# Residual pre-norm graph layer with max aggregation over first 25 neighbours

A Trainium2 kernel in raw Bass, and a series of changes to it. Each change is traced through the code, then its result is given.

For each of 8 batches the sync queue loads `x`, the transposed adjacency and `xT`; GpSimd makes the non-edge flags, the normalisation factors and the low half of `h16`, and later adds `xT_in` to `act_out` and stores the sum. The Tensor engine numbers every node's edges by matmuls, gathers neighbour features with one-hot matmuls into `gathered[0]` and `gathered[1]`, and runs the transposes and the dense layer through `dense_ps`. The Scalar engine turns PSUM counts into `valid` and `code`, builds `h32` and evacuates `dense_ps`, while the Vector engine makes the one-hots and keeps the running maximum in `agg`. Eight slots per source block are static, 64 per batch, and a dynamic `tail` handles nodes that need more, up to 25. Order across engines comes from counting semaphores, most of whose thresholds grow with the batch index.

## The reference

~~~python
import numpy as np
import jax
import jax.numpy as jnp
def _softmax(x, axis=-1):
    return jax.nn.softmax(x, axis=axis)
def _gelu(x):
    return jax.nn.gelu(x, approximate=True)
def _silu(x):
    return jax.nn.silu(x)
def _sigmoid(x):
    return jax.nn.sigmoid(x)
def _layernorm(x, axis=-1, eps=1e-05):
    m = jnp.mean(x, axis=axis, keepdims=True)
    v = jnp.var(x, axis=axis, keepdims=True)
    return (x - m) / jnp.sqrt(v + eps)
def _scatter_add(tgt, idx, src, axis=0):
    return tgt.at[idx].add(src)
def _segment_sum(src, seg, n):
    return jax.ops.segment_sum(src, seg, n)
kernel_name = 'mk_adj_preln_d1_adj_r2_a41190'
def setup_inputs(seed: int=0):
    np.random.seed(seed)
    _w = jnp.asarray
    def _rec_inputs():
        import jax
        import jax.numpy as jnp
        _gk = jax.random.key(seed)
        x = -0.0005146 + 1 * jax.random.normal(jax.random.fold_in(_gk, 1), (8, 1024, 128), jnp.float32)
        _a = jax.random.bernoulli(jax.random.fold_in(_gk, 2), 0.015625, (8, 1024, 1024))
        adj = _a.astype(jnp.int32)
        return (x, adj)
    x, adj = _rec_inputs()
    def _L0_gnn_setup():
        import jax, jax.numpy as jnp
        import numpy as np
        B, N, C, OUT, S = (4, 1024, 128, 128, 25)
        DENSITY = 0.008
        key = jax.random.key(seed)
        kA, kX, kW = jax.random.split(key, 3)
        A = jax.random.bernoulli(kA, DENSITY, (B, N, N)).astype(jnp.int32)
        X = jax.random.normal(kX, (B, N, C), dtype=jnp.float32)
        W = jax.random.normal(kW, (2 * C, OUT), dtype=jnp.float32) * np.float32(1.0 / np.sqrt(2 * C))
        b = jnp.zeros((OUT,), dtype=jnp.float32)
        return {'A': A, 'X': X, 'W': W, 'b': b}
    _L0_gnn_all = _L0_gnn_setup()
    _L0_gnn_in = {k: v for k, v in _L0_gnn_all.items() if k in ('W', 'b')}
    del _L0_gnn_all
    return {'x': x, 'adj': adj, 'L0_gnn_W': _L0_gnn_in['W'], 'L0_gnn_b': _L0_gnn_in['b']}
def reference(x, adj, L0_gnn_W, L0_gnn_b):
    import jax
    import jax.numpy as jnp
    def _L0_gnn_ref(A, X, W, b):
        import jax, jax.numpy as jnp
        import numpy as np
        B, N, C, OUT, S = (4, 1024, 128, 128, 25)
        DENSITY = 0.008
        mask = A != 0
        neg_inf = jnp.float32(-jnp.inf)
        pri = -jnp.arange(N, dtype=jnp.float32)
        scores = jnp.where(mask, pri, neg_inf)
        vals, idx = jax.lax.top_k(scores, S)
        valid = vals > neg_inf
        feats = jax.vmap(lambda x, i: x[i])(X, idx)
        feats = jnp.where(valid[..., None], feats, neg_inf)
        agg = feats.max(axis=2)
        degree = mask.sum(axis=-1)
        agg = jnp.where((degree <= S)[..., None], jnp.maximum(agg, 0.0), agg)
        h = jnp.concatenate([X, agg], axis=-1)
        out = jax.nn.relu(jnp.einsum('bnf,fo->bno', h, W) + b)
        return out
    h = jnp.maximum(_layernorm(x, axis=-1), 0.0)
    x = x + _L0_gnn_ref(adj, h, L0_gnn_W, L0_gnn_b)
    return x
_drawn_inputs = setup_inputs
def setup_inputs(seed=0):
    import zlib
    import numpy as np
    out = dict(_drawn_inputs(seed))
    spreads = {'L0_gnn_b': (0.0, 0.1)}
    factors = {}
    for name, (base, spread) in spreads.items():
        noise = np.random.default_rng([zlib.crc32(name.encode()), seed]).standard_normal(out[name].shape)
        drawn = base * np.exp(spread * noise) if base else spread * noise
        out[name] = jnp.asarray(drawn.astype(out[name].dtype))
    for name, factor in factors.items():
        out[name] = (out[name] * factor).astype(out[name].dtype)
    return out
~~~

## The kernel

This version passes the check below.

~~~python
from contextlib import ExitStack
import concourse.bass as bass
from concourse import mybir
F32 = mybir.dt.float32
F16 = mybir.dt.float16
I32 = mybir.dt.int32
ALU = mybir.AluOpType
ACT = mybir.ActivationFunctionType
P = 128
LIMIT = 25
EPS = 1e-5
SCALE = 4096.0
STATIC = 8
EDGE = 1050
MARK = 512
CODE_AT = MARK // 2
LOOKAHEAD = 3
ONEHOTS = 4
WIDTH = 512
def adj_preln_kernel(nc, x, xT, adjT, W, b, outT):
    B, N, C = x.shape
    K = N // P
    H = N // WIDTH
    PREP = H * K
    SLOTS = K * STATIC
    SPREAD = SLOTS // PREP
    ctx = ExitStack()
    with ctx:
        def sb(name, shape, dt):
            return ctx.enter_context(nc.sbuf_tensor(name, shape, dt))
        def sem(name):
            return ctx.enter_context(nc.semaphore(name))
        adj_in = sb("adj_in", [P, K, N], I32)
        nonedge = sb("nonedge", [P, K, N], F16)
        valid = sb("valid", [P, 2, WIDTH], F16)
        code = sb("code", [P, 2, K, N], F16)
        onehot = sb("onehot", [P, ONEHOTS, N], F16)
        tail_onehot = sb("tail_onehot", [P, N], F16)
        x_in = sb("x_in", [P, K, C], F32)
        stats = sb("stats", [P, K, 6], F32)
        mv = sb("mv", [P, K, 2], F32)
        var_eps = sb("var_eps", [P, K], F32)
        rstd = sb("rstd", [P, K], F32)
        rstd_s = sb("rstd_s", [P, K], F32)
        mean_neg = sb("mean_neg", [P, K], F32)
        shift = sb("shift", [P, K], F32)
        h32 = sb("h32", [P, K, C], F32)
        h16 = sb("h16", [P, 2, 2, K, C], F16)
        hT = sb("hT", [P, N], F32)
        agg = sb("agg", [P, N], F32)
        xT_in = sb("xT_in", [P, N], F32)
        act_out = sb("act_out", [P, N], F32)
        out_sb = sb("out_sb", [P, N], F32)
        over = sb("over", [P, 2], F32)
        over_sum = sb("over_sum", [P, 1], F32)
        over_int = sb("over_int", [P, 1], I32)
        over_junk = sb("over_junk", [P, WIDTH], F16)
        tail_last = sb("tail_last", [1, 2, K], I32)
        w_in = sb("w_in", [P, 2, C], F32)
        w_sb = sb("w_sb", [P, 2, C], F32)
        b_sb = sb("b_sb", [P, 1], F32)
        count_here = sb("count_here", [P, P], F16)
        count_rest = sb("count_rest", [P, P], F16)
        number = sb("number", [P, P], F16)
        ident = sb("ident", [P, P], F16)
        pick_row = sb("pick_row", [P, K, P], F16)
        iota_i = sb("iota_i", [P, K], I32)
        iota_s = sb("iota_s", [P, LIMIT + 1], I32)
        iota_f = sb("iota_f", [P, K], F32)
        valid_bias = sb("valid_bias", [P, K], F32)
        code_bias = sb("code_bias", [P, 1], F32)
        over_bias = sb("over_bias", [P, 1], F32)
        slot_code = sb("slot_code", [P, LIMIT + 1], F32)
        minus_half = sb("minus_half", [P, K], F32)
        gathered = [ctx.enter_context(nc.psum_tensor(f"gathered{i}", [P, N], F32)) for i in range(2)]
        ordinal_ps = ctx.enter_context(nc.psum_tensor("ordinal_ps", [P, WIDTH], F32))
        number_ps = ctx.enter_context(nc.psum_tensor("number_ps", [P, WIDTH], F32))
        degree_ps = ctx.enter_context(nc.psum_tensor("degree_ps", [P, WIDTH], F32))
        dense_ps = ctx.enter_context(nc.psum_tensor("dense_ps", [P, WIDTH], F32))
        adj_loaded = [sem(f"adj_loaded{k}") for k in range(K)]
        x_loaded = sem("x_loaded")
        xT_loaded = sem("xT_loaded")
        w_loaded = sem("w_loaded")
        const_set = sem("const_set")
        const_ready = sem("const_ready")
        bias_ready = sem("bias_ready")
        w_ready = sem("w_ready")
        nonedge_ready = sem("nonedge_ready")
        ordinal_ready = sem("ordinal_ready")
        valid_ready = sem("valid_ready")
        number_ready = sem("number_ready")
        code_ready = sem("code_ready")
        over_ready = sem("over_ready")
        over_summed = sem("over_summed")
        over_converted = sem("over_converted")
        tail_loaded = sem("tail_loaded")
        onehot_ready = sem("onehot_ready")
        gather_ready = sem("gather_ready")
        max_done = sem("max_done")
        tail_onehot_ready = sem("tail_onehot_ready")
        tail_gather_ready = sem("tail_gather_ready")
        tail_max_done = sem("tail_max_done")
        agg_done = sem("agg_done")
        stats_part = sem("stats_part")
        stats_ready = sem("stats_ready")
        pool_step = sem("pool_step")
        norm_ready = sem("norm_ready")
        h32_ready = sem("h32_ready")
        hi_ready = sem("hi_ready")
        lo_ready = sem("lo_ready")
        dense_ready = sem("dense_ready")
        dense_read = sem("dense_read")
        added = sem("added")
        stored = sem("stored")
        passed = {name: sem(f"{name}_passed") for name in ("pool", "dve", "pe")}
        def hold(eng, name, semaphore, value):
            eng.wait_ge(semaphore, value)
            eng.sem_inc(passed[name], 1)
        block = ctx.enter_context(nc.Block())
        @block.sync
        def _(sp):
            for part in range(2):
                sp.dma_start(w_in[:, part, :], W[part * C:(part + 1) * C, :]).then_inc(w_loaded, 16)
            sp.dma_start(b_sb[:, :], b.rearrange("(o u) -> o u", u=1)).then_inc(w_loaded, 16)
            def load(nb, first):
                if not first:
                    sp.wait_ge(hi_ready, nb)
                    sp.wait_ge(stats_ready, nb)
                sp.dma_start(x_in[:, :, :], x[nb].rearrange("(k p) c -> p k c", p=P)).then_inc(x_loaded, 16)
                for k in range(K):
                    if not first:
                        sp.wait_ge(nonedge_ready, K * (nb - 1) + k + 1)
                    sp.dma_start(adj_in[:, k, :], adjT[nb, k * P:(k + 1) * P, :]).then_inc(adj_loaded[k], 16)
            def load_xT(nb, first):
                if not first:
                    sp.wait_ge(added, nb + 1)
                sp.dma_start(xT_in[:, :], xT[nb]).then_inc(xT_loaded, 16)
            load(0, True)
            load_xT(0, True)
            load(1, False)
            with sp.Fori(2, B) as nb:
                load(nb, False)
                load_xT(nb - 1, False)
            load_xT(B - 1, False)
        @block.gpsimd
        def _(pool):
            pool.sem_inc(added, 1)
            n_set = 0
            for t, v in ((count_here, 1.0), (count_rest, 1.0), (number, 1.0), (ident, 0.0), (pick_row, 0.0),
                         (minus_half, -0.5), (over_bias, P / 2 - STATIC)):
                pool.memset(t[:] if len(t.shape) == 2 else t[:, :, :], v).then_inc(const_set, 1)
                n_set += 1
            pool.iota(iota_i[:, :], [[P, K]], base=0, channel_multiplier=1).then_inc(const_set, 1)
            pool.iota(iota_s[:, :], [[1, LIMIT + 1]], base=0, channel_multiplier=0).then_inc(const_set, 1)
            n_set += 2
            pool.wait_ge(const_set, n_set)
            for t, sign, base in ((count_here, 1, 0), (number, 1, 0), (count_rest, -1, -1)):
                pool.affine_select(out=t[:, :], in_=t[:, :], compare_op=ALU.is_ge, fill=0.0, base=base,
                                   pattern=[[sign, P]], channel_multiplier=-sign).then_inc(const_set, 1)
            pool.tensor_copy(iota_f[:, :], iota_i[:, :]).then_inc(const_set, 1)
            pool.tensor_copy(slot_code[:, :], iota_s[:, :]).then_inc(const_set, 1)
            n_set += 5
            pool.wait_ge(const_set, n_set)
            for t, diagonal in ((count_here, 1.0 - EDGE), (count_rest, float(EDGE)), (number, 1.0 + MARK),
                                (ident, 1.0)):
                pool.affine_select(out=t[:, :], in_=t[:, :], compare_op=ALU.not_equal, fill=diagonal, base=0,
                                   pattern=[[-1, P]], channel_multiplier=1).then_inc(const_ready, 1)
            for k in range(K):
                pool.memset(pick_row[:, k, k:k + 1], 1.0).then_inc(const_ready, 1)
            pool.tensor_scalar(valid_bias[:, :], iota_f[:, :], -1.0, LIMIT - 0.5, ALU.mult, ALU.add).then_inc(bias_ready, 1)
            pool.tensor_scalar(code_bias[:, :], iota_f[:, 0:1], 0.5, 0.5, ALU.mult, ALU.add).then_inc(bias_ready, 1)
            def nonedges(nb, ks):
                for k in ks:
                    hold(pool, "pool", adj_loaded[k], 16 * (nb + 1))
                    if not (isinstance(nb, int) and nb == 0):
                        hold(pool, "pool", ordinal_ready, PREP * (nb - 1) + min(PREP, (H - 1) * K + k + 2))
                    pool.tensor_scalar(nonedge[:, k, :], adj_in[:, k, :], 0.0, None, ALU.is_equal).then_inc(nonedge_ready, 1)
            def norm(nb):
                hold(pool, "pool", stats_ready, nb + 1)
                if not (isinstance(nb, int) and nb == 0):
                    hold(pool, "pool", h32_ready, nb)
                pool.tensor_scalar(var_eps[:, :], mv[:, :, 1], EPS, None, ALU.add).then_inc(pool_step, 1)
                pool.tensor_scalar(mean_neg[:, :], mv[:, :, 0], -1.0, None, ALU.mult).then_inc(pool_step, 1)
                hold(pool, "pool", pool_step, 4 * nb + 2)
                pool.tensor_tensor(rstd[:, :], var_eps[:, :], minus_half[:, :], ALU.pow).then_inc(pool_step, 1)
                hold(pool, "pool", pool_step, 4 * nb + 3)
                pool.tensor_scalar(rstd_s[:, :], rstd[:, :], SCALE, None, ALU.mult).then_inc(pool_step, 1)
                hold(pool, "pool", pool_step, 4 * nb + 4)
                pool.tensor_tensor(shift[:, :], mean_neg[:, :], rstd_s[:, :], ALU.mult).then_inc(norm_ready, 1)
            def low_part(nb, par):
                pool.wait_ge(hi_ready, nb + 1)
                pool.tensor_tensor(h16[:, par, 1, :, :], h32[:, :, :], h16[:, par, 0, :, :], ALU.subtract).then_inc(lo_ready, 1)
            def tail_counts(nb, par):
                hold(pool, "pool", over_ready, H * (nb + 1))
                pool.tensor_tensor(over_sum[0:K, :], over[0:K, 0:1], over[0:K, 1:2], ALU.add).then_inc(over_summed, 1)
                hold(pool, "pool", over_summed, nb + 1)
                if not (isinstance(nb, int) and nb == 0):
                    hold(pool, "pool", tail_loaded, 16 * nb)
                pool.tensor_copy(over_int[0:K, :], over_sum[0:K, :]).then_inc(over_converted, 1)
                hold(pool, "pool", over_converted, nb + 1)
                pool.dma_start(tail_last[0:1, par, :], over_int[0:K, :]).then_inc(tail_loaded, 16)
            def finish(b):
                pool.wait_ge(dense_read, 4 * b + 5)
                pool.wait_ge(xT_loaded, 16 * (b + 1))
                if not (isinstance(b, int) and b == 0):
                    pool.wait_ge(stored, 16 * b)
                pool.tensor_tensor(out_sb[:, :], act_out[:, :], xT_in[:, :], ALU.add).then_inc(added, 1)
                pool.wait_ge(added, b + 2)
                pool.dma_start(outT[b], out_sb[:, :]).then_inc(stored, 16)
            nonedges(0, range(K))
            norm(0)
            low_part(0, 0)
            tail_counts(0, 0)
            nonedges(1, range(K // 2))
            with pool.Fori(1, B - 1) as nb:
                par = nb & 1
                nonedges(nb, range(K // 2, K))
                norm(nb)
                low_part(nb, par)
                nonedges(nb + 1, range(K // 2))
                tail_counts(nb, par)
                finish(nb - 1)
            nonedges(B - 1, range(K // 2, K))
            norm(B - 1)
            low_part(B - 1, (B - 1) & 1)
            tail_counts(B - 1, (B - 1) & 1)
            finish(B - 2)
            finish(B - 1)
            pool.wait_ge(stored, 16 * B)
        @block.scalar
        def _(act):
            act.sem_inc(dense_read, 1)
            act.wait_ge(bias_ready, 2)
            act.wait_ge(const_set, 7)
            def edges(nb, p):
                half, k = divmod(p, K)
                act.wait_ge(ordinal_ready, PREP * nb + p + 1)
                if not (isinstance(nb, int) and nb == 0 and p < 2):
                    act.wait_ge(number_ready, PREP * nb + p - 1)
                act.activation(valid[:, p % 2, :], ordinal_ps[:, :], ACT.Sign,
                               bias=valid_bias[:, k:k + 1]).then_inc(valid_ready, 1)
            def codes(nb, par, p):
                half, k = divmod(p, K)
                act.wait_ge(number_ready, PREP * nb + p + 1)
                if p == 0 and not (isinstance(nb, int) and nb < 2):
                    act.wait_ge(agg_done, nb - 1)
                act.activation(code[:, par, k, half * WIDTH:(half + 1) * WIDTH], number_ps[:, :], ACT.Identity,
                               bias=code_bias[:, :], scale=0.5).then_inc(code_ready, 1)
                if k == K - 1:
                    if not (isinstance(nb, int) and nb == 0):
                        act.wait_ge(over_summed, nb)
                    if half:
                        act.wait_ge(over_ready, H * nb + half)
                    act.activation(over_junk[0:K, :], degree_ps[0:K, :], ACT.Relu, bias=over_bias[0:K, :], scale=0.5,
                                   accum_out=over[0:K, half:half + 1]).then_inc(over_ready, 1)
            def make_h(nb, par):
                act.wait_ge(x_loaded, 16 * (nb + 1))
                act.wait_ge(norm_ready, nb + 1)
                if not (isinstance(nb, int) and nb == 0):
                    act.wait_ge(lo_ready, nb)
                for k in range(K):
                    last = act.activation(h32[:, k, :], x_in[:, k, :], ACT.Relu, bias=shift[:, k:k + 1],
                                          scale=rstd_s[:, k:k + 1])
                last.then_inc(h32_ready, 1)
                act.wait_ge(h32_ready, nb + 1)
                act.activation(h16[:, par, 0, :, :], h32[:, :, :], ACT.Copy).then_inc(hi_ready, 1)
            def copy_hT(b, half):
                act.wait_ge(dense_ready, 4 * b + half + 1)
                act.activation(hT[:, half * WIDTH:(half + 1) * WIDTH], dense_ps[:, :], ACT.Copy).then_inc(dense_read, 1)
            def relu_out(b, half):
                act.wait_ge(dense_ready, 4 * b + 3 + half)
                if half == 0:
                    act.wait_ge(added, b + 1)
                act.activation(act_out[:, half * WIDTH:(half + 1) * WIDTH], dense_ps[:, :], ACT.Relu,
                               bias=b_sb[:, :]).then_inc(dense_read, 1)
            def body(b, par_next, last):
                for p in range(PREP):
                    if not last:
                        edges(b + 1, p)
                        codes(b + 1, par_next, p)
                    if p == 3 or p == 5:
                        copy_hT(b, (p - 3) // 2)
                    if p == 11 and not last:
                        make_h(b + 1, par_next)
                for half in range(H):
                    relu_out(b, half)
            for p in range(PREP):
                edges(0, p)
                codes(0, 0, p)
            make_h(0, 0)
            act.wait_ge(w_loaded, 48)
            with act.Fori(0, B - 1) as b:
                body(b, (b + 1) & 1, False)
            body(B - 1, 0, True)
        @block.vector
        def _(dve):
            dve.wait_ge(w_loaded, 48)
            dve.tensor_scalar(w_sb[:, :, :], w_in[:, :, :], 1.0 / SCALE, None, ALU.mult).then_inc(w_ready, 1)
            def stats_of(nb, k):
                if k == 0:
                    dve.wait_ge(x_loaded, 16 * (nb + 1))
                dve.bn_stats(stats[:, k, :], x_in[:, k, :]).then_inc(stats_part, 1)
            def means_of(nb, k):
                if k == 0:
                    hold(dve, "dve", stats_part, K * (nb + 1))
                    if not (isinstance(nb, int) and nb == 0):
                        hold(dve, "dve", norm_ready, nb)
                last = dve.bn_aggr(mv[:, k, :], stats[:, k, :])
                if k == K - 1:
                    last.then_inc(stats_ready, 1)
            def make_onehot(b, par, n):
                k, s = n // STATIC, n % STATIC + 1
                if n == 0:
                    dve.wait_ge(code_ready, PREP * (b + 1))
                if n > LOOKAHEAD or (n < LOOKAHEAD and not (isinstance(b, int) and b == 0)):
                    dve.wait_ge(gather_ready, SLOTS * b + n + 1 - ONEHOTS)
                dve.tensor_scalar(onehot[:, n % ONEHOTS, :], code[:, par, k, :], float(CODE_AT + s), None,
                                  ALU.is_equal).then_inc(onehot_ready, 1)
            def take_max(b, n):
                dve.wait_ge(gather_ready, SLOTS * b + n + 1)
                if n == 0:
                    dve.tensor_scalar(agg[:, :], gathered[0][:, :], 0.0, None, ALU.max).then_inc(max_done, 1)
                else:
                    dve.wait_ge(max_done, SLOTS * b + n)
                    dve.tensor_tensor(agg[:, :], gathered[n % 2][:, :], agg[:, :], ALU.max).then_inc(max_done, 1)
            def tail(b, par, done):
                hold(dve, "dve", tail_loaded, 16 * (b + 1))
                for k in range(K):
                    over_k = dve.value_load(tail_last[0:1, par, k:k + 1], min_val=0, max_val=N)
                    with dve.If(over_k > 0):
                        with dve.Fori(STATIC + 1, LIMIT + 1) as s:
                            with dve.If(over_k + STATIC + 1 > s):
                                dve.reg_add(done, done, 1)
                                d = dve.snap(done)
                                dve.tensor_scalar(tail_onehot[:, :], code[:, par, k, :], float(CODE_AT),
                                                  slot_code[:, bass.ds(s, 1)], ALU.subtract,
                                                  ALU.is_equal).then_inc(tail_onehot_ready, 1)
                                dve.wait_ge(tail_gather_ready, d)
                                dve.wait_ge(max_done, SLOTS * (b + 1))
                                dve.tensor_tensor(agg[:, :], gathered[0][:, :], agg[:, :], ALU.max).then_inc(tail_max_done, 1)
                                hold(dve, "dve", tail_max_done, d)
            def body(b, par, par_next, last, done):
                for n in range(SLOTS):
                    ahead = n + LOOKAHEAD
                    if ahead < SLOTS:
                        make_onehot(b, par, ahead)
                    elif not last:
                        make_onehot(b + 1, par_next, ahead - SLOTS)
                    take_max(b, n)
                    if not last and 2 * K <= n < 3 * K:
                        stats_of(b + 1, n - 2 * K)
                    if not last and 3 * K <= n < 4 * K:
                        means_of(b + 1, n - 3 * K)
                tail(b, par, done)
                dve.wait_ge(max_done, SLOTS * (b + 1))
                dve.sem_inc(agg_done, 1)
            for k in range(K):
                stats_of(0, k)
            for k in range(K):
                means_of(0, k)
            dve.wait_ge(const_set, 14)
            for n in range(LOOKAHEAD):
                make_onehot(0, 0, n)
            done = dve.alloc_register("tail_slots_done")
            dve.reg_mov(done, 0)
            with dve.Fori(0, B - 1) as b:
                body(b, b & 1, (b + 1) & 1, False, done)
            body(B - 1, (B - 1) & 1, 0, True, done)
        @block.tensor
        def _(pe):
            pe.wait_ge(const_ready, 4 + K)
            def order(nb, p):
                half, k = divmod(p, K)
                cols = slice(half * WIDTH, (half + 1) * WIDTH)
                pe.wait_ge(nonedge_ready, K * nb + k + 1)
                if not (isinstance(nb, int) and nb == 0 and p == 0):
                    pe.wait_ge(valid_ready, PREP * nb + p)
                if k:
                    pe.matmul(ordinal_ps[:, :], count_rest[:, :], nonedge[:, k - 1, cols], start=False, stop=False,
                              skip_group_check=True)
                pe.matmul(ordinal_ps[:, :], count_here[:, :], nonedge[:, k, cols], start=(k == 0), stop=True,
                          skip_group_check=True).then_inc(ordinal_ready, 1)
            def renumber(nb, p):
                half, k = divmod(p, K)
                pe.wait_ge(valid_ready, PREP * nb + p + 1)
                if not (isinstance(nb, int) and nb == 0 and p == 0):
                    pe.wait_ge(code_ready, PREP * nb + p)
                if k == 0 and not (isinstance(nb, int) and nb == 0 and half == 0):
                    pe.wait_ge(over_ready, H * nb + half)
                pe.matmul(degree_ps[:, :], pick_row[:, k, :], valid[:, p % 2, :], start=(k == 0), stop=(k == K - 1),
                          skip_group_check=True)
                pe.matmul(number_ps[:, :], number[:, :], valid[:, p % 2, :], start=True,
                          stop=True).then_inc(number_ready, 1)
            def products(buf, par, k, hot):
                for part in range(2):
                    for half in range(H):
                        cols = slice(half * WIDTH, (half + 1) * WIDTH)
                        last = pe.matmul(buf[:, cols], h16[:, par, part, k, :], hot[:, cols], start=(part == 0),
                                         stop=(part == 1))
                return last
            def gather(b, par, n):
                pe.wait_ge(onehot_ready, SLOTS * b + n + 1)
                if n > 1:
                    pe.wait_ge(max_done, SLOTS * b + n - 1)
                products(gathered[n % 2], par, n // STATIC, onehot[:, n % ONEHOTS, :]).then_inc(gather_ready, 1)
            def transpose_h(b, par, half):
                pe.wait_ge(dense_read, 4 * b + half + 1)
                chunks = WIDTH // P
                for q in range(chunks):
                    for part in range(2):
                        last = pe.matmul(dense_ps[:, q * P:(q + 1) * P], h16[:, par, part, half * chunks + q, :],
                                         ident[:, :], start=(part == 0), stop=(part == 1))
                last.then_inc(dense_ready, 1)
            def dense(b, half):
                cols = slice(half * WIDTH, (half + 1) * WIDTH)
                if half == 0:
                    pe.wait_ge(agg_done, b + 1)
                pe.wait_ge(dense_read, 4 * b + 3 + half)
                pe.matmul(dense_ps[:, :], w_sb[:, 0, :], hT[:, cols], start=True, stop=False)
                pe.matmul(dense_ps[:, :], w_sb[:, 1, :], agg[:, cols], start=False, stop=True).then_inc(dense_ready, 1)
            def tail(b, par, done):
                hold(pe, "pe", tail_loaded, 16 * (b + 1))
                for k in range(K):
                    over_k = pe.value_load(tail_last[0:1, par, k:k + 1], min_val=0, max_val=N)
                    with pe.If(over_k > 0):
                        hold(pe, "pe", max_done, SLOTS * (b + 1))
                        with pe.Fori(STATIC + 1, LIMIT + 1) as s:
                            with pe.If(over_k + STATIC + 1 > s):
                                pe.reg_add(done, done, 1)
                                d = pe.snap(done)
                                pe.wait_ge(tail_onehot_ready, d)
                                products(gathered[0], par, k, tail_onehot).then_inc(tail_gather_ready, 1)
                                hold(pe, "pe", tail_max_done, d)
            def body(b, par, last, done):
                pe.wait_ge(lo_ready, b + 1)
                for n in range(SLOTS):
                    gather(b, par, n)
                    if not last:
                        if n % SPREAD == 0:
                            order(b + 1, n // SPREAD)
                        if n % SPREAD == SPREAD // 2:
                            renumber(b + 1, n // SPREAD)
                    if n == 12 or n == 20:
                        transpose_h(b, par, (n - 12) // 8)
                tail(b, par, done)
                for half in range(H):
                    dense(b, half)
            for p in range(PREP):
                order(0, p)
                renumber(0, p)
            pe.wait_ge(w_ready, 1)
            done = pe.alloc_register("tail_slots_done")
            pe.reg_mov(done, 0)
            with pe.Fori(0, B - 1) as b:
                body(b, b & 1, False, done)
            body(B - 1, (B - 1) & 1, True, done)
def kernel(x, adj, L0_gnn_W, L0_gnn_b):
    import numpy as np
    import concourse.bacc as bacc
    from concourse.bass_utils import run_bass_kernel_spmd
    x = np.asarray(x)
    arrays = {
        "x": np.ascontiguousarray(x),
        "x_by_channel": np.ascontiguousarray(x.transpose(0, 2, 1)),
        "adj_by_source": np.ascontiguousarray(np.asarray(adj).transpose(0, 2, 1)),
        "W": np.ascontiguousarray(L0_gnn_W),
        "b": np.ascontiguousarray(L0_gnn_b),
    }
    nc = bacc.Bacc("TRN2", target_bir_lowering=False, num_devices=1)
    args = [nc.dram_tensor(name, a.shape, mybir.dt.from_np(a.dtype), kind="ExternalInput").ap()
            for name, a in arrays.items()]
    B, N, C = x.shape
    out = nc.dram_tensor("out_by_channel", (B, C, N), F32, kind="ExternalOutput").ap()
    adj_preln_kernel(nc, *args, out)
    r = run_bass_kernel_spmd(nc, [arrays], core_ids=[0])
    return np.ascontiguousarray(r.results[0]["out_by_channel"].transpose(0, 2, 1))
~~~

## The check

Each version is built for the chip and then run in the instruction-level simulator with its race detector on. The run must end, and the outputs must be finite and agree with the reference within bounds. A version can fail by a data race (a PSUM bank conflict among them), a semaphore race, a deadlock, NaN or inf, wrong values, a read of memory that it has not written, or a refusal by the build. The simulator fills memory that was never written with NaN and refuses most reads of bytes that still belong to an earlier tile.

## Change 1, to the kernel above

This one passes the check and is taken as given; a later change starts from it.

~~~diff
--- before.py
+++ after.py
@@ -133,7 +133,7 @@
                     sp.dma_start(adj_in[:, k, :], adjT[nb, k * P:(k + 1) * P, :]).then_inc(adj_loaded[k], 16)
             def load_xT(nb, first):
                 if not first:
-                    sp.wait_ge(added, nb + 1)
+                    sp.wait_ge(added, nb)
                 sp.dma_start(xT_in[:, :], xT[nb]).then_inc(xT_loaded, 16)
             load(0, True)
             load_xT(0, True)
@@ -144,7 +144,6 @@
             load_xT(B - 1, False)
         @block.gpsimd
         def _(pool):
-            pool.sem_inc(added, 1)
             n_set = 0
             for t, v in ((count_here, 1.0), (count_rest, 1.0), (number, 1.0), (ident, 0.0), (pick_row, 0.0),
                          (minus_half, -0.5), (over_bias, P / 2 - STATIC)):
@@ -200,12 +199,12 @@
                 hold(pool, "pool", over_converted, nb + 1)
                 pool.dma_start(tail_last[0:1, par, :], over_int[0:K, :]).then_inc(tail_loaded, 16)
             def finish(b):
-                pool.wait_ge(dense_read, 4 * b + 5)
+                pool.wait_ge(dense_read, 4 * b + 4)
                 pool.wait_ge(xT_loaded, 16 * (b + 1))
                 if not (isinstance(b, int) and b == 0):
                     pool.wait_ge(stored, 16 * b)
                 pool.tensor_tensor(out_sb[:, :], act_out[:, :], xT_in[:, :], ALU.add).then_inc(added, 1)
-                pool.wait_ge(added, b + 2)
+                pool.wait_ge(added, b + 1)
                 pool.dma_start(outT[b], out_sb[:, :]).then_inc(stored, 16)
             nonedges(0, range(K))
             norm(0)
@@ -229,7 +228,6 @@
             pool.wait_ge(stored, 16 * B)
         @block.scalar
         def _(act):
-            act.sem_inc(dense_read, 1)
             act.wait_ge(bias_ready, 2)
             act.wait_ge(const_set, 7)
             def edges(nb, p):
@@ -270,7 +268,7 @@
             def relu_out(b, half):
                 act.wait_ge(dense_ready, 4 * b + 3 + half)
                 if half == 0:
-                    act.wait_ge(added, b + 1)
+                    act.wait_ge(added, b)
                 act.activation(act_out[:, half * WIDTH:(half + 1) * WIDTH], dense_ps[:, :], ACT.Relu,
                                bias=b_sb[:, :]).then_inc(dense_read, 1)
             def body(b, par_next, last):
@@ -312,7 +310,7 @@
                 k, s = n // STATIC, n % STATIC + 1
                 if n == 0:
                     dve.wait_ge(code_ready, PREP * (b + 1))
-                if n > LOOKAHEAD or (n < LOOKAHEAD and not (isinstance(b, int) and b == 0)):
+                if not (isinstance(b, int) and b == 0 and n < ONEHOTS):
                     dve.wait_ge(gather_ready, SLOTS * b + n + 1 - ONEHOTS)
                 dve.tensor_scalar(onehot[:, n % ONEHOTS, :], code[:, par, k, :], float(CODE_AT + s), None,
                                   ALU.is_equal).then_inc(onehot_ready, 1)
@@ -400,11 +398,12 @@
                 return last
             def gather(b, par, n):
                 pe.wait_ge(onehot_ready, SLOTS * b + n + 1)
-                if n > 1:
+                if n:
                     pe.wait_ge(max_done, SLOTS * b + n - 1)
                 products(gathered[n % 2], par, n // STATIC, onehot[:, n % ONEHOTS, :]).then_inc(gather_ready, 1)
             def transpose_h(b, par, half):
-                pe.wait_ge(dense_read, 4 * b + half + 1)
+                if not (isinstance(b, int) and b == 0 and half == 0):
+                    pe.wait_ge(dense_read, 4 * b + half)
                 chunks = WIDTH // P
                 for q in range(chunks):
                     for part in range(2):
@@ -415,7 +414,7 @@
                 cols = slice(half * WIDTH, (half + 1) * WIDTH)
                 if half == 0:
                     pe.wait_ge(agg_done, b + 1)
-                pe.wait_ge(dense_read, 4 * b + 3 + half)
+                pe.wait_ge(dense_read, 4 * b + 2 + half)
                 pe.matmul(dense_ps[:, :], w_sb[:, 0, :], hT[:, cols], start=True, stop=False)
                 pe.matmul(dense_ps[:, :], w_sb[:, 1, :], agg[:, cols], start=False, stop=True).then_inc(dense_ready, 1)
             def tail(b, par, done):
~~~

## Change 2, to the kernel above

~~~diff
--- before.py
+++ after.py
@@ -324,7 +324,7 @@
                     dve.wait_ge(max_done, SLOTS * b + n)
                     dve.tensor_tensor(agg[:, :], gathered[n % 2][:, :], agg[:, :], ALU.max).then_inc(max_done, 1)
             def tail(b, par, done):
-                hold(dve, "dve", tail_loaded, 16 * (b + 1))
+                dve.wait_ge(tail_loaded, 16 * (b + 1))
                 for k in range(K):
                     over_k = dve.value_load(tail_last[0:1, par, k:k + 1], min_val=0, max_val=N)
                     with dve.If(over_k > 0):
@@ -338,7 +338,7 @@
                                 dve.wait_ge(tail_gather_ready, d)
                                 dve.wait_ge(max_done, SLOTS * (b + 1))
                                 dve.tensor_tensor(agg[:, :], gathered[0][:, :], agg[:, :], ALU.max).then_inc(tail_max_done, 1)
-                                hold(dve, "dve", tail_max_done, d)
+                                dve.wait_ge(tail_max_done, d)
             def body(b, par, par_next, last, done):
                 for n in range(SLOTS):
                     ahead = n + LOOKAHEAD
~~~

The change replaces the two `hold` calls in the Vector engine's `tail` with plain `wait_ge` calls, so `passed["dve"]` is no longer incremented there. Two things are to be checked: whether `value_load` of `tail_last` runs only after `tail_loaded` has reached its value, and whether the wait on `tail_max_done` takes effect before the enclosing `If` and `Fori` move on.

`tail_loaded` gains 16 per batch from one DMA, and `hold(pool, "pool", tail_loaded, 16 * nb)` keeps the next batch's DMA back until the earlier count is full. The value 16(b+1) is therefore reached only when batch b's DMA has landed; the Trainium skill's DMA page says that only the full 16 means this. The plain wait stands in the Vector stream where the wait inside `hold` stood, ahead of `value_load`. Besides that wait `hold` only ran `eng.sem_inc(passed[name], 1)`, and no line waits on `passed`. The load reads landed counts.

`dve.wait_ge(tail_max_done, d)` uses the `d` snapped in the same trip and closes the inner `If`, so the stream meets it before the next trip or the exit. The next trip is ordered a second time: the Tensor engine passes its own hold on `tail_max_done` at d before the `products` that raise `tail_gather_ready` to d+1, which the Vector engine awaits before it reads `agg` again. On exit `agg_done` is incremented after the wait.

Verdict: it passes the check.

Result: the version passed the check.

## Change 3, on top of change 2

~~~diff
--- before.py
+++ after.py
@@ -312,7 +312,7 @@
                 k, s = n // STATIC, n % STATIC + 1
                 if n == 0:
                     dve.wait_ge(code_ready, PREP * (b + 1))
-                if n > LOOKAHEAD or (n < LOOKAHEAD and not (isinstance(b, int) and b == 0)):
+                if not (isinstance(b, int) and b == 0 and n < ONEHOTS):
                     dve.wait_ge(gather_ready, SLOTS * b + n + 1 - ONEHOTS)
                 dve.tensor_scalar(onehot[:, n % ONEHOTS, :], code[:, par, k, :], float(CODE_AT + s), None,
                                   ALU.is_equal).then_inc(onehot_ready, 1)
@@ -338,7 +338,7 @@
                                 dve.wait_ge(tail_gather_ready, d)
                                 dve.wait_ge(max_done, SLOTS * (b + 1))
                                 dve.tensor_tensor(agg[:, :], gathered[0][:, :], agg[:, :], ALU.max).then_inc(tail_max_done, 1)
-                                dve.wait_ge(tail_max_done, d)
+                                hold(dve, "dve", tail_max_done, d)
             def body(b, par, par_next, last, done):
                 for n in range(SLOTS):
                     ahead = n + LOOKAHEAD
~~~

The change rewrites the condition on the `gather_ready` wait in `make_onehot` and puts `hold` back on `tail_max_done` in the Vector engine's `tail`, leaving `tail_loaded` a plain wait. Two things are to be checked: whether the `gather_ready` wait at `n == LOOKAHEAD` can always be met, and whether `value_load` of `tail_last` runs only after `tail_loaded` has reached its value.

The old condition left out n = 3 in every batch, while n > 3 and n < 3 keep the treatment they had: the three prologue calls have int b = 0 and still skip. So one wait is new, `gather_ready` at 64b + 3 + 1 - 4 = 64b, made at n = 0 of `body`. In the `Fori` loop's first trip b is a loop variable of value 0 and the threshold is 0, met at once. For b ≥ 1 the Vector engine has already passed `take_max(b - 1, 63)`, which waited for 64(b-1) + 64 = 64b. The wait can always be met, and it covers gather 63, the last reader of `onehot` slot 3.

`tail_loaded` rises by 16 per batch. `tail_counts` holds on the previous full count before it rewrites `over_int` and issues its DMA, so 16(b+1) means that batch b's row of `tail_last` has landed. The plain wait stands ahead of `value_load` in the Vector stream. The restored `hold` waits for the same `tail_max_done` at `d` and adds an increment of `passed["dve"]`, on which no line waits.

Verdict: it passes the check.

Result: the version passed the check.

## Change 4, on top of change 1

~~~diff
--- before.py
+++ after.py
@@ -139,11 +139,12 @@
             load_xT(0, True)
             load(1, False)
             with sp.Fori(2, B) as nb:
+                load_xT(nb - 1, False)
                 load(nb, False)
-                load_xT(nb - 1, False)
             load_xT(B - 1, False)
         @block.gpsimd
         def _(pool):
+            pool.sem_inc(added, 1)
             n_set = 0
             for t, v in ((count_here, 1.0), (count_rest, 1.0), (number, 1.0), (ident, 0.0), (pick_row, 0.0),
                          (minus_half, -0.5), (over_bias, P / 2 - STATIC)):
~~~

The change issues `load_xT(nb - 1)` before `load(nb)` in the sync loop and has GpSimd increment `added` once at its start. Two things are to be checked: whether the sync queue, `nonedges` and `finish` can all advance without waiting on one another in a cycle, and whether each wait on `added` still implies the add that guards `xT_in`, `act_out` or `out_sb` has completed.

In loop trip nb the sync queue now waits for `added` nb-1 before `load(nb)`. With the new increment, trip 2 is met at once and trip 3 needs the add of `finish(0)`. That add follows `nonedges(2, range(4))`, which needs `load(2)`, issued a trip earlier. Each later trip also needs only a batch whose loads are already issued, so sync, `nonedges` and `finish` form no cycle.

`xT_in` is one buffer. `load_xT(0, True)` issues the first write without a wait, nine DMAs of `load(1)` follow, and `load_xT(1)` comes next. Its wait for `added` 1 is met by the new increment, with no add done. Besides it, between the two writes the queue awaits only `hi_ready` 1, `stats_ready` 1 and `nonedge_ready` 1 to 8; their producers consume `load(0)`, issued before the first `xT` DMA, and none awaits `xT_loaded`. The Trainium skill's DMA page says that the same queue does not order two DMAs' writes. Both writes to `xT_in` can be in flight together, a race. The store in `finish`, whose `added` wait is also spent, lies later in the run.

Verdict: it fails with a data race.

Result: the version failed with a data race.

~~~text
RaceCondition: Single-core race (core 0)
WRITE(xT_in) without proper synchronization with prior op WRITE(xT_in) that updates xT_loaded to 16, but this WRITE only waited on xT_loaded >= 0. Both are SDMA packets (numbered per (queue, engine) ring, over the whole run, in the order their producers registered them): prior is packets on HWDGE queue of SP (qSPDynamicHW) engines 0,1,2,3,4,5,6,7,8,9,10,11,12,13,14,15 (#12 on engine 0); current is packets on HWDGE queue of SP (qSPDynamicHW) engines 0,1,2,3,4,5,6,7,8,9,10,11,12,13,14,15 (#22 on engine 0): same ring (engine 0), but no packet from #12 up to (not including) #22 carries DMB or WB,  [cut]
[cut]
~~~
